# A change to a kernel

A Trainium2 kernel in Tile for eight cores. Each change is traced through the code before it is run; then its result is given, and at the end why.

## The kernel

This version passes the check below.

~~~python
import math
import numpy as np
from concourse import bass, mybir
from concourse.libnrt import (
    PhysicalAddress,
    get_dma_mask_from_physical,
    logical_to_physical_core_id,
)
F32 = mybir.dt.float32
F16 = mybir.dt.float16
I32 = mybir.dt.int32
BF16 = mybir.dt.bfloat16
I16 = mybir.dt.int16
AF = mybir.ActivationFunctionType
OP = mybir.AluOpType
AX = mybir.AxisListType
ET = mybir.EngineType
EPS = 1e-5
CORES = ("core_a", "core_b", "hbm")
def input_shard_spec():
    return {"L0_attn_values": (CORES, None, None)}
GAIN = 16.0
def _attn_table():
    stds = np.array([1.0, 2.0, 4.0, 8.0])
    p = np.arange(128)[:, None]
    tab = np.zeros((128, 4, 257), np.float64)
    for j, s in enumerate(stds):
        even = 2 * (p - np.arange(128)[None, :]) + s
        odd = 2 * (p - np.arange(129)[None, :]) + 1 + s
        dist = np.concatenate([even, odd], axis=1)
        tab[:, j, :] = GAIN * np.exp(-0.5 * (dist / s) ** 2) / (s * math.sqrt(2.0 * math.pi))
    return tab.astype(np.float16).reshape(128, 4 * 257)
def kernel(tc, ins, outs):
    nc = tc.nc
    out = outs[0]
    v, s, g, pe = nc.vector, nc.scalar, nc.gpsimd, nc.tensor
    tab_d = nc.inline_tensor(_attn_table(), "gauss")
    engines = {ET.PE, ET.Activation, ET.DVE, ET.Pool, ET.SP}
    with (
        tc.sbuf_pool(name="c", bufs=1) as C,
        tc.psum_pool(name="ps", bufs=1) as PS,
        tc.manual_schedule(engines=engines),
    ):
        def sb(name, shape, dt=F32):
            return C.tile(shape, dt, name=name)
        def ps(name, bank, shape, dt=F32):
            return PS.tile(shape, dt, name=name, tag=f"b{bank}")
        x = sb("x", [128, 2, 128], BF16)
        nc.sync.dma_start(
            out=x[:].rearrange("p t d -> p (t d)"),
            in_=ins["L0_attn_values"][0].rearrange("(p t) d -> p (t d)", t=2),
        )
        win = sb("win", [128, 128], BF16)
        s.dma_start(out=win[:], in_=ins["L0_attn_input_weights"][:, :])
        tab = sb("tab", [128, 4, 257], F16)
        nc.sync.dma_start(out=tab[:].rearrange("p j c -> p (j c)"), in_=tab_d[:, :])
        wout = sb("wout", [128, 128], BF16)
        nc.sync.dma_start(out=wout[:], in_=ins["L0_attn_output_weight"][:, :])
        ones = sb("ones", [128, 128], BF16)
        v.memset(ones[:], 1.0)
        eps_t = {}
        for i, val in enumerate((EPS, EPS * EPS)):
            eps_t[val] = sb(f"eps{i}", [128, 1])
            v.memset(eps_t[val][:], val)
        prm = sb("prm", [128, 4, 128], BF16)
        v.memset(prm[:], 0.0)
        gep = sb("gep", [128, 2, 128], BF16)
        v.memset(gep[:], 0.0)
        b1 = sb("b1", [128, 512], BF16)
        v.memset(b1[:], 0.0)
        nc.sync.dma_start(out=prm[0:8, 1, :], in_=ins["L0_ffn_ln_g"][:, :])
        w1 = sb("w1", [128, 8, 512], BF16)
        w2 = sb("w2", [128, 8, 4, 128], BF16)
        w1d = ins["L0_ffn_W1"].rearrange("e d f -> d e f")
        w2d = ins["L0_ffn_W2"].rearrange("e (m c) d -> m e (c d)", c=4)
        for h in range(4):
            es = slice(2 * h, 2 * h + 2)
            nc.sync.dma_start(out=w1[:, es, :], in_=w1d[:, es, :])
        for h in range(4):
            es = slice(2 * h, 2 * h + 2)
            nc.sync.dma_start(out=w2[:, es].rearrange("m e c d -> m e (c d)"), in_=w2d[:, es, :])
        warm = sb("warm", [128, 1])
        s.activation(warm[:], ones[:, 0:1], AF.Abs_reciprocal_sqrt)
        ident = sb("ident", [128, 128], BF16)
        g.affine_select(ident[:], ones[:], [[-1, 128]], OP.is_equal, 0.0, base=0, channel_multiplier=1)
        ident16 = sb("ident16", [128, 128], F16)
        g.affine_select(ident16[:], ones[:], [[-1, 128]], OP.is_equal, 0.0, base=0, channel_multiplier=1)
        g.dma_start(out=prm[0:8, 0, :], in_=ins["L0_ffn_centroids"][:, :])
        g.dma_start(out=b1[0:8, :], in_=ins["L0_ffn_b1"][:, :])
        g.dma_start(out=prm[0:8, 2, :], in_=ins["L0_ffn_ln_b"][:, :])
        g.dma_start(out=prm[0:8, 3, :], in_=ins["L0_ffn_b2"][:, :])
        cmat = sb("cmat", [128, 128], BF16)
        g.tensor_scalar(cmat[:], ident[:], 1.0, -1.0 / 128, OP.mult, OP.add)
        tri = sb("tri", [128, 128], BF16)
        g.affine_select(tri[:], ones[:], [[1, 128]], OP.is_gt, 0.0, base=0, channel_multiplier=-1)
        base3 = sb("base3", [128, 2, 8], BF16)
        g.iota(base3[:], [[0, 2], [2, 8]], base=0, channel_multiplier=0, allow_small_or_imprecise_dtypes=True)
        first8 = sb("first8", [128, 2, 8])
        g.iota(first8[:], [[0, 2], [-1, 8]], base=8, channel_multiplier=0, allow_small_or_imprecise_dtypes=True)
        woutp = sb("woutp", [128, 128], BF16)
        g.tensor_copy(
            woutp[:].rearrange("o (j a e) -> o j a e", j=4, a=2),
            wout[:].rearrange("o (a j e) -> o j a e", a=2, j=4),
        )
        codeT = sb("codeT", [128, 4])
        g.iota(codeT[0:64, :], [[512, 4]], base=0, channel_multiplier=1, allow_small_or_imprecise_dtypes=True)
        g.iota(codeT[64:128, :], [[512, 4]], base=256, channel_multiplier=1, allow_small_or_imprecise_dtypes=True)
        code = sb("code", [128, 512], I16)
        g.iota(code[:].rearrange("p (a b) -> p a b", a=8), [[256, 8], [1, 64]], base=0, channel_multiplier=0)
        zj = ps("zj", 7, [128, 4, 128])
        def stats(src, name):
            st = sb(name, [128, 2, 3])
            v.bn_stats(st[:].rearrange("p a b -> p (a b)"), src)
            return st
        def rsqrt(st, name, mul=1.0, eps=EPS):
            r = sb(name, [128, 2])
            s.activation(r[:], st[:, :, 2], AF.Abs_reciprocal_sqrt, bias=eps_t[eps][:], scale=mul / 128)
            return r
        st1 = stats(x[:].rearrange("p t d -> p d t"), "st1")
        xm = sb("xm", [128, 2, 128], F16)
        for t in range(2):
            v.tensor_scalar(xm[:, t], x[:, t], st1[:, t, 1:2], 1.0 / GAIN, OP.subtract, OP.mult)
        r1 = rsqrt(st1, "r1")
        tpw = ps("tpw", 2, [128, 2, 128], BF16)
        pe.transpose(tpw[:, 0, :], win[:], ident[:])
        winT = sb("winT", [128, 128], BF16)
        s.activation(
            winT[:].rearrange("i (j a e) -> i j a e", j=4, a=2),
            tpw[:, 0, :].rearrange("i (a j e) -> i j a e", a=2, j=4),
            AF.Copy,
        )
        xnT = [sb(f"xnT{t}", [128, 128], F16) for t in range(2)]
        tpn = [ps(f"tpn{t}", t, [128, 128], F16) for t in range(2)]
        pe.transpose(tpn[0][:], xm[:, 0, :], ident16[:])
        pe.transpose(tpn[1][:], xm[:, 1, :], ident16[:])
        v.tensor_copy(xnT[0][:], tpn[0][:])
        s.copy(xnT[1][:], tpn[1][:])
        v_ps = [ps(f"v_ps{t}", 3 + t, [128, 128]) for t in range(2)]
        pe.matmul(v_ps[0][:], lhsT=xnT[0][:], rhs=winT[:], start=True, stop=True)
        cc_ps = ps("cc_ps", 1, [128, 5, 8])
        pe.matmul(cc_ps[:, 0, :], lhsT=prm[:, 0, :], rhs=ident[:, 0:8], start=True, stop=True)
        pe.matmul(v_ps[1][:], lhsT=xnT[1][:], rhs=winT[:], start=True, stop=True)
        cTr = sb("cTr", [128, 8], BF16)
        s.copy(cTr[:], cc_ps[:, 0, :])
        vh = [sb(f"vh{t}", [128, 128], F16) for t in range(2)]
        v.tensor_scalar(vh[0][:], v_ps[0][:], r1[:, 0:1], None, OP.mult)
        s.activation(vh[1][:], v_ps[1][:], AF.Copy, scale=r1[:, 1:2])
        pe.matmul(zj[:, 0, 0:8], lhsT=prm[:, 1, :], rhs=ident[:, 0:8], start=True, stop=True)
        pe.transpose(tpw[:, 1, :], woutp[:], ident[:])
        woutT = sb("woutT", [128, 128], BF16)
        s.copy(woutT[:], tpw[:, 1, :])
        pe.matmul(cc_ps[:, 1, :], lhsT=cmat[:], rhs=cTr[:], start=True, stop=True)
        cT = sb("cT", [128, 2, 8], BF16)
        v.tensor_copy(cT[:, 0, :], cc_ps[:, 1, :])
        v.tensor_tensor(cT[:, 1, :], cc_ps[:, 1, :], cT[:, 0, :], OP.subtract)
        gT = sb("gT", [128, 8])
        v.tensor_copy(gT[:], zj[:, 0, 0:8])
        w1g = sb("w1g", [128, 8, 512], BF16)
        def gain(e, eng, cs=slice(0, 512)):
            if eng is s:
                s.activation(w1g[:, e, cs], w1[:, e, cs], AF.Copy, scale=gT[:, e : e + 1])
            else:
                eng.tensor_scalar(w1g[:, e, cs], w1[:, e, cs], gT[:, e : e + 1], None, OP.mult)
        lo, hi = slice(0, 256), slice(256, 512)
        gain(3, g, lo)
        at_ps = [ps(f"at_ps{t}", 5 + t, [128, 128]) for t in range(2)]
        def mix(kb):
            for t in range(2):
                for j in range(4):
                    off = 0 if t == kb else (129 if kb == 0 else 128)
                    pe.matmul(
                        at_ps[t][32 * j : 32 * j + 32, :],
                        lhsT=vh[kb][:, 32 * j : 32 * j + 32],
                        rhs=tab[:, j, off : off + 128],
                        start=kb == 0, stop=kb == 1, tile_position=(0, 32 * j), skip_group_check=True,
                    )
        mix(0)
        mix(1)
        ah = [sb(f"ah{t}", [128, 128], F16) for t in range(2)]
        v.tensor_copy(ah[0][:], at_ps[0][:])
        s.copy(ah[1][:], at_ps[1][:])
        gain(1, s)
        w1gv = w1g[:].rearrange("d e (m c) -> d e c m", c=4)
        w1v = w1[:].rearrange("d e (m c) -> d e c m", c=4)
        b1v = b1[:].rearrange("e (m c) -> e c m", c=4)
        h_ps, hps = {}, {}
        def onehot(e, n):
            return ident[:, e : e + 1].to_broadcast([128, n])
        def bias_b(pair, chunks=(0, 1, 2, 3)):
            if chunks[0] > 0:
                pass
            elif pair < 3:
                hp = ps(f"h_ps{pair}", (3, 4, 2)[pair], [128, 4, 2, 64])
                h_ps[pair] = [hp[:, f] for f in range(4)]
                hps[pair] = hp
            else:
                hp = hps[3] = ps("h_ps3", 1, [128, 2, 2, 64])
                hp6 = hps[4] = ps("h_ps4", 6, [128, 2, 2, 64])
                h_ps[pair] = [hp[:, 0], hp[:, 1]] + [hp6[:, f] for f in range(2)]
            for f in chunks:
                pe.matmul(
                    h_ps[pair][f], lhsT=b1v[:, f, :],
                    rhs=ident[:, 2 * pair : 2 * pair + 2].unsqueeze(2).to_broadcast([128, 2, 64]),
                    start=f == 0 or (pair == 3 and f == 2), stop=False, skip_group_check=True,
                )
        def bias_l(pair, which=(0, 1)):
            for i in which:
                e = 2 * pair + i
                for f in range(4):
                    pe.matmul(
                        h_ps[pair][f][:, i], lhsT=w1v[:, e, f, :], rhs=bTh[:, e : e + 1].to_broadcast([128, 64]),
                        start=False, stop=False, skip_group_check=True,
                    )
        bias_b(0, (0, 1))
        for i in range(2):
            pe.matmul(cc_ps[:, 2, :], lhsT=woutp[:], rhs=cT[:, i, :], start=i == 0, stop=i == 1)
        wc = sb("wc", [128, 8], F16)
        v.tensor_copy(wc[:], cc_ps[:, 2, :])
        gain(0, v)
        a_ps = ps("a_ps", 0, [128, 2, 128])
        for t in range(2):
            pe.matmul(a_ps[:, t], lhsT=ah[t][:], rhs=woutT[:], start=True, stop=True)
        bias_b(0, (2, 3))
        l1_ps = ps("l1_ps", 5, [128, 2, 8])
        for t in range(2):
            for i in range(2):
                pe.matmul(l1_ps[:, t, :], lhsT=xnT[t][:], rhs=cT[:, i, :], start=i == 0, stop=i == 1)
        l2_ps = ps("l2_ps", 6, [128, 2, 8])
        for t in range(2):
            pe.matmul(l2_ps[:, t, :], lhsT=ah[t][:], rhs=wc[:], start=True, stop=True)
        pe.matmul(cc_ps[:, 4, :], lhsT=prm[:, 2, :], rhs=ident[:, 0:8], start=True, stop=True)
        l1 = sb("l1", [128, 2, 8])
        s.activation(l1[:], l1_ps[:], AF.Copy, scale=GAIN)
        l2 = sb("l2", [128, 2, 8])
        s.copy(l2[:], l2_ps[:])
        st2 = stats(a_ps[:].rearrange("p t d -> p d t"), "st2")
        bTh = sb("bTh", [128, 8], BF16)
        s.copy(bTh[:], cc_ps[:, 4, :])
        ra = rsqrt(st2, "ra")
        bT = sb("bT", [128, 8])
        s.copy(bT[:], cc_ps[:, 4, :])
        gain(2, v)
        gain(3, v, hi)
        gain(4, s)
        gain(6, s)
        bias_b(1)
        bias_l(0)
        bias_l(1)
        lg = sb("lg", [128, 2, 8])
        g.tensor_tensor(lg[:], l2[:], ra[:].unsqueeze(2).to_broadcast([128, 2, 8]), OP.mult)
        g.tensor_tensor(lg[:], lg[:], l1[:], OP.add)
        gain(5, g, lo)
        x2p = sb("x2p", [128, 2, 128])
        for t in range(2):
            v.scalar_tensor_tensor(x2p[:, t], a_ps[:, t], ra[:, t : t + 1], x[:, t], OP.mult, OP.add)
        mx = sb("mx", [128, 2])
        v.tensor_reduce(mx[:], lg[:], AX.X, OP.max)
        st3 = stats(x2p[:].rearrange("p t d -> p d t"), "st3")
        ge = gep[:, :, 0:8]
        v.tensor_tensor(ge, lg[:], mx[:].unsqueeze(2).to_broadcast([128, 2, 8]), OP.is_ge)
        bias_b(2)
        rk_ps = ps("rk_ps", 5, [128, 2, 8])
        pe.matmul(rk_ps[:], lhsT=ones[:], rhs=base3[:], start=True, stop=False, skip_group_check=True)
        pe.matmul(rk_ps[:, 0:2, :], lhsT=tri[:], rhs=ge, start=False, stop=False, skip_group_check=True)
        pe.matmul(rk_ps[:, 1, :], lhsT=ones[:, 0:128], rhs=ge[:, 0, :], start=False, stop=True, skip_group_check=True)
        cnt_ps = ps("cnt_ps", 1, [128, 8])
        for t in range(2):
            pe.matmul(cnt_ps[:], lhsT=ones[:, 0:128], rhs=ge[:, t, :], start=t == 0, stop=t == 1)
        rx = rsqrt(st3, "rx", 1.0 + EPS, EPS * EPS)
        cnt = sb("cnt", [128, 8])
        s.copy(cnt[:], cnt_ps[:])
        nm3 = sb("nm3", [128, 2])
        g.tensor_scalar(nm3[:], st3[:, :, 1], -1.0, 0.0, OP.mult, OP.add)
        tk = sb("tk", [128, 2, 128], BF16)
        xc = sb("xc", [128, 128])
        sl = sb("sl", [128, 2, 8])
        slot = sb("slot", [128, 2])
        v.tensor_scalar(xc[:], x2p[:, 0], st3[:, 0, 1:2], None, OP.subtract)
        for t in range(2):
            v.tensor_tensor_reduce(sl[:, t], rk_ps[:, t], ge[:, t], 1.0, 0.0, OP.mult, OP.add, slot[:, t : t + 1])
        s.activation(tk[:, 0], xc[:], AF.Copy, scale=rx[:, 0:1])
        g.tensor_scalar(tk[:, 1], x2p[:, 1], nm3[:, 1:2], rx[:, 1:2], OP.add, OP.mult)
        rt = rsqrt(st3, "rt")
        s16 = sb("s16", [128, 2], F16)
        s.copy(s16[:], slot[:])
        gain(5, s, hi)
        P = sb("P", [128, 2, 512], BF16)
        for cs in (lo, hi):
            for t in range(2):
                v.tensor_scalar(P[:, t, cs], code[:, cs], slot[:, t : t + 1], None, OP.is_equal)
        bias_l(2)
        bias_b(3)
        xs_ps = [ps(f"xs_ps{i}", 5 * i, [128, 4, 64]) for i in range(2)]
        def gather(i, t):
            pe.matmul(xs_ps[i][:].rearrange("p a b -> p (a b)"), lhsT=tk[:, t], rhs=P[:, t, 256 * i : 256 * i + 256], start=t == 0, stop=t == 1)
        gather(0, 0)
        gather(0, 1)
        for t in range(2):
            pe.matmul(zj[:, 2 + t], lhsT=gep[:, t, :], rhs=ident[:], start=t == 0, stop=True, skip_group_check=True)
        for t in range(2):
            pe.matmul(zj[:, t], lhsT=s16[:, t : t + 1].to_broadcast([128, 128]), rhs=ident16[:], start=False, stop=True, skip_group_check=True)
        gather(1, 0)
        gather(1, 1)
        bias_l(3)
        rowge = sb("rowge", [128, 512], F16)
        s.copy(rowge[:], zj[:].rearrange("p t n -> p (t n)"))
        row, geT = rowge[:, 0:256], rowge[:, 256:512]
        xs = sb("xs", [128, 8, 64], BF16)
        S = sb("S", [128, 4, 256], BF16)
        def scat(b, eng):
            eng.tensor_scalar(S[:, b], row, codeT[:, b : b + 1], None, OP.is_equal)
        tr = sb("tr", [128, 2, 128], BF16)
        for t in range(2):
            g.tensor_scalar(tr[:, t], x2p[:, t], nm3[:, t : t + 1], rt[:, t : t + 1], OP.add, OP.mult)
        scat(2, g)
        scat(3, g)
        for i in range(2):
            es = slice(2 * i, 2 * i + 2)
            v.tensor_copy(xs[:, es], xs_ps[0][:, es])
        v.tensor_copy(xs[:, 4:8], xs_ps[1][:])
        gain(7, v)
        scat(0, v)
        x2 = sb("x2", [128, 2, 128])
        mr = sb("mr", [128, 2])
        g.tensor_tensor(mr[:], st2[:, :, 1], ra[:], OP.mult)
        g.tensor_scalar(mr[:], mr[:], -1.0, 0.0, OP.mult, OP.add)
        for t in range(2):
            g.tensor_scalar(x2[:, t], x2p[:, t], mr[:, t : t + 1], 1.0, OP.add, OP.mult)
        h = sb("h", [128, 4, 4, 2, 64], BF16)
        y_ps = [ps(f"y_ps{i}", (0, 5, 3, 4)[i], [128, 128]) for i in range(4)]
        y = sb("y", [128, 4, 128], BF16)
        for e in range(8):
            if e == 6:
                for t in range(2):
                    pe.matmul(zj[:, t], lhsT=geT[:, 128 * t : 128 * t + 128], rhs=prm[:, 3, :], start=t == 0, stop=False, skip_group_check=True)
                for t in range(2):
                    pe.matmul(zj[:, t], lhsT=ident[:], rhs=tr[:, t], start=False, stop=False, skip_group_check=True)
            for f in range(4):
                pe.matmul(h_ps[e // 2][f][:, e % 2], lhsT=w1gv[:, e, f, :], rhs=xs[:, e, :], start=False, stop=True, skip_group_check=True)
        def h_src(b, lo, hi):
            if b < 3:
                return hps[b][:, lo:hi]
            return hps[3 + lo // 2][:]
        def relu_act(b, lo=0, hi=4):
            s.activation(h[:, b, lo:hi], h_src(b, lo, hi), AF.Relu)
        def relu_dve(b, lo=0, hi=4):
            v.tensor_scalar(h[:, b, lo:hi], h_src(b, lo, hi), 0.0, None, OP.max)
        relu_act(0)
        relu_dve(1)
        relu_act(2)
        relu_dve(3, 0, 2)
        full = sb("full", [128, 8])
        total = sb("total", [128, 1])
        flag = sb("flag", [128, 1], I32)
        v.scalar_tensor_tensor(full[:], cnt[:], 64.0, cnt[:], OP.is_gt, OP.add, accum_out=total[:])
        scat(1, v)
        v.tensor_scalar(flag[:], total[:], 256.0, None, OP.not_equal)
        relu_act(3, 2, 4)
        for b in range(4):
            for f in range(4):
                for i in range(2):
                    e = 2 * b + i
                    pe.matmul(
                        y_ps[b][64 * i : 64 * i + 64, :], lhsT=h[:, b, f, i, :], rhs=w2[:, e, f, :],
                        start=f == 0, stop=f == 3, tile_position=(0, 64 * i), skip_group_check=True,
                    )
        for b, copy in enumerate((s.copy, s.copy, s.copy, s.copy)):
            copy(y[:, b], y_ps[b][:])
        z_ps = zj[:, 0:2]
        for b in range(4):
            for t in range(2):
                pe.matmul(z_ps[:, t], lhsT=S[:, b, 128 * t : 128 * t + 128], rhs=y[:, b], start=False, stop=t == 1 and b == 3, skip_group_check=True)
        over = nc.values_load(flag[0:1, 0:1], engines=[ET.PE, ET.Activation, ET.DVE], min_val=0, max_val=1)
        with tc.If(over != 0):
            cand = sb("cand", [128, 2, 8])
            v.tensor_tensor(cand[:], ge, first8[:], OP.mult)
            top = sb("top", [128, 2])
            v.tensor_reduce(top[:], cand[:], AX.X, OP.max)
            one = sb("one", [128, 2, 8])
            v.tensor_tensor(one[:], cand[:], top[:].unsqueeze(2).to_broadcast([128, 2, 8]), OP.is_ge)
            xn_ps = ps("xnf_ps", 0, [128, 2, 128], BF16)
            for t in range(2):
                pe.transpose(xn_ps[:, t, :], tk[:, t, :], ident[:])
            xnf = sb("xnf", [128, 256], BF16)
            s.copy(xnf[:], xn_ps[:].rearrange("p t d -> p (t d)"))
            zf = sb("zf", [128, 2, 128])
            v.tensor_copy(zf[:], tr[:])
            for e in range(8):
                xg = sb(f"xg{e % 2}", [128, 256], BF16)
                s.activation(xg[:], xnf[:], AF.Identity, bias=bT[:, e : e + 1], scale=gT[:, e : e + 1])
                hf = sb(f"hf{e % 2}", [128, 4, 256], BF16)
                for k in range(2):
                    hf_ps = ps(f"hf_ps{e}{k}", 1 + k, [128, 2, 256])
                    for i in range(2):
                        f = 2 * k + i
                        pe.matmul(hf_ps[:, i], lhsT=b1v[:, f, :], rhs=onehot(e, 256), start=i == 0, stop=False, skip_group_check=True)
                        pe.matmul(hf_ps[:, i], lhsT=w1v[:, e, f, :], rhs=xg[:], start=False, stop=True, skip_group_check=True)
                    s.activation(hf[:, 2 * k : 2 * k + 2], hf_ps[:], AF.Relu)
                yf_ps = ps(f"yf_ps{e}", 3, [128, 2, 128])
                for t in range(2):
                    pe.matmul(yf_ps[:, t], lhsT=onehot(e, 128), rhs=prm[:, 3, :], start=t == 0, stop=False, skip_group_check=True)
                    for f in range(4):
                        pe.matmul(yf_ps[:, t], lhsT=hf[:, f, 128 * t : 128 * t + 128], rhs=w2[:, e, f, :], start=False, stop=f == 3, skip_group_check=True)
                for t in range(2):
                    v.scalar_tensor_tensor(zf[:, t], yf_ps[:, t], one[:, t, e : e + 1], zf[:, t], OP.mult, OP.add)
            v.tensor_copy(z_ps[:], zf[:])
        st4 = stats(z_ps[:].rearrange("p t d -> p d t"), "st4")
        rz = rsqrt(st4, "rz")
        u = sb("u", [128, 2, 128])
        res = sb("res", [128, 2, 128], BF16)
        for t in range(2):
            v.tensor_scalar(u[:, t], z_ps[:, t], st4[:, t, 1:2], None, OP.subtract)
        for t in range(2):
            v.scalar_tensor_tensor(res[:, t], u[:, t], rz[:, t : t + 1], x2[:, t], OP.mult, OP.add)
        recv = [C.tile([128, n, 256], BF16, name=f"recv{i}") for i, n in enumerate((3, 4))]
        first = (1, 4, 8)
        outv = out.rearrange("r (p t) d -> p r (t d)", t=2)
        mine = res[:].rearrange("p t d -> p (t d)")
        s.dma_start(out=outv[:, 0], in_=mine)
        with tc.collective(replica_groups=[list(range(8))], shared_outs=[r[:] for r in recv], sems=2) as coll:
            for arm in tc.SwitchCoreId([ET.Pool, ET.SP], n=512):
                rank = arm.logical % 8
                root = logical_to_physical_core_id(arm.logical - rank, arm.node_id_4 & 1, trn_type="TRN2")
                if rank == 0:
                    coll.wait_entry_barrier(synchronizes=[r[:] for r in recv])
                    for i, got in enumerate(coll.sems):
                        inc = 0
                        for r in range(first[i], first[i + 1]):
                            src = logical_to_physical_core_id(arm.logical + r, arm.node_id_4 & 1, trn_type="TRN2")
                            inc += bin(get_dma_mask_from_physical(src, arm.pa.phys)).count("1")
                        coll.wait_inc(got, inc, acquire=[recv[i][:]])
                    for i in range(2):
                        nc.sync.dma_start(out=outv[:, first[i] : first[i + 1]], in_=recv[i][:])
                else:
                    i = int(rank >= first[1])
                    dst = PhysicalAddress.from_phys(root)
                    coll.remote_dma(
                        recv[i][:, rank - first[i]], mine,
                        remote_sem=coll.sems[i], pid=dst.pnc, routing_id=dst.rid,
                        dma_engine_mask=get_dma_mask_from_physical(arm.pa.phys, root),
                    )
~~~

## The check

Each version is built for the chip and then run in the instruction-level simulator with its race detector on. The run must end, and the outputs must be finite and agree with the reference within bounds. A version can fail by a data race, a semaphore race, a deadlock, NaN or inf, wrong values, a read of memory that it has not written, or a refusal by the build. The simulator fills memory that was never written with NaN and refuses most reads of bytes that still belong to an earlier tile. Tile gives a tile its slot at its first write; tiles of one tag take their slots in the order in which the code first writes them, while other ready work may be reordered; a deadlock over slots is found when the kernel is built.

## Change 1, to the kernel above

~~~diff
--- before.py
+++ after.py
@@ -68,6 +68,7 @@
         v.memset(gep[:], 0.0)
         b1 = sb("b1", [128, 512], BF16)
         v.memset(b1[:], 0.0)
+        s.dma_start(out=b1[0:8, :], in_=ins["L0_ffn_b1"][:, :])
         nc.sync.dma_start(out=prm[0:8, 1, :], in_=ins["L0_ffn_ln_g"][:, :])
         w1 = sb("w1", [128, 8, 512], BF16)
         w2 = sb("w2", [128, 8, 4, 128], BF16)
@@ -86,7 +87,6 @@
         ident16 = sb("ident16", [128, 128], F16)
         g.affine_select(ident16[:], ones[:], [[-1, 128]], OP.is_equal, 0.0, base=0, channel_multiplier=1)
         g.dma_start(out=prm[0:8, 0, :], in_=ins["L0_ffn_centroids"][:, :])
-        g.dma_start(out=b1[0:8, :], in_=ins["L0_ffn_b1"][:, :])
         g.dma_start(out=prm[0:8, 2, :], in_=ins["L0_ffn_ln_b"][:, :])
         g.dma_start(out=prm[0:8, 3, :], in_=ins["L0_ffn_b2"][:, :])
         cmat = sb("cmat", [128, 128], BF16)
@@ -135,52 +135,6 @@
         pe.transpose(tpn[1][:], xm[:, 1, :], ident16[:])
         v.tensor_copy(xnT[0][:], tpn[0][:])
         s.copy(xnT[1][:], tpn[1][:])
-        v_ps = [ps(f"v_ps{t}", 3 + t, [128, 128]) for t in range(2)]
-        pe.matmul(v_ps[0][:], lhsT=xnT[0][:], rhs=winT[:], start=True, stop=True)
-        cc_ps = ps("cc_ps", 1, [128, 5, 8])
-        pe.matmul(cc_ps[:, 0, :], lhsT=prm[:, 0, :], rhs=ident[:, 0:8], start=True, stop=True)
-        pe.matmul(v_ps[1][:], lhsT=xnT[1][:], rhs=winT[:], start=True, stop=True)
-        cTr = sb("cTr", [128, 8], BF16)
-        s.copy(cTr[:], cc_ps[:, 0, :])
-        vh = [sb(f"vh{t}", [128, 128], F16) for t in range(2)]
-        v.tensor_scalar(vh[0][:], v_ps[0][:], r1[:, 0:1], None, OP.mult)
-        s.activation(vh[1][:], v_ps[1][:], AF.Copy, scale=r1[:, 1:2])
-        pe.matmul(zj[:, 0, 0:8], lhsT=prm[:, 1, :], rhs=ident[:, 0:8], start=True, stop=True)
-        pe.transpose(tpw[:, 1, :], woutp[:], ident[:])
-        woutT = sb("woutT", [128, 128], BF16)
-        s.copy(woutT[:], tpw[:, 1, :])
-        pe.matmul(cc_ps[:, 1, :], lhsT=cmat[:], rhs=cTr[:], start=True, stop=True)
-        cT = sb("cT", [128, 2, 8], BF16)
-        v.tensor_copy(cT[:, 0, :], cc_ps[:, 1, :])
-        v.tensor_tensor(cT[:, 1, :], cc_ps[:, 1, :], cT[:, 0, :], OP.subtract)
-        gT = sb("gT", [128, 8])
-        v.tensor_copy(gT[:], zj[:, 0, 0:8])
-        w1g = sb("w1g", [128, 8, 512], BF16)
-        def gain(e, eng, cs=slice(0, 512)):
-            if eng is s:
-                s.activation(w1g[:, e, cs], w1[:, e, cs], AF.Copy, scale=gT[:, e : e + 1])
-            else:
-                eng.tensor_scalar(w1g[:, e, cs], w1[:, e, cs], gT[:, e : e + 1], None, OP.mult)
-        lo, hi = slice(0, 256), slice(256, 512)
-        gain(3, g, lo)
-        at_ps = [ps(f"at_ps{t}", 5 + t, [128, 128]) for t in range(2)]
-        def mix(kb):
-            for t in range(2):
-                for j in range(4):
-                    off = 0 if t == kb else (129 if kb == 0 else 128)
-                    pe.matmul(
-                        at_ps[t][32 * j : 32 * j + 32, :],
-                        lhsT=vh[kb][:, 32 * j : 32 * j + 32],
-                        rhs=tab[:, j, off : off + 128],
-                        start=kb == 0, stop=kb == 1, tile_position=(0, 32 * j), skip_group_check=True,
-                    )
-        mix(0)
-        mix(1)
-        ah = [sb(f"ah{t}", [128, 128], F16) for t in range(2)]
-        v.tensor_copy(ah[0][:], at_ps[0][:])
-        s.copy(ah[1][:], at_ps[1][:])
-        gain(1, s)
-        w1gv = w1g[:].rearrange("d e (m c) -> d e c m", c=4)
         w1v = w1[:].rearrange("d e (m c) -> d e c m", c=4)
         b1v = b1[:].rearrange("e (m c) -> e c m", c=4)
         h_ps, hps = {}, {}
@@ -203,6 +157,55 @@
                     rhs=ident[:, 2 * pair : 2 * pair + 2].unsqueeze(2).to_broadcast([128, 2, 64]),
                     start=f == 0 or (pair == 3 and f == 2), stop=False, skip_group_check=True,
                 )
+        bias_b(0)
+        v_ps = [ps(f"v_ps{t}", 6 * t, [128, 128]) for t in range(2)]
+        pe.matmul(v_ps[0][:], lhsT=xnT[0][:], rhs=winT[:], start=True, stop=True)
+        cc_ps = ps("cc_ps", 1, [128, 5, 8])
+        pe.matmul(cc_ps[:, 0, :], lhsT=prm[:, 0, :], rhs=ident[:, 0:8], start=True, stop=True)
+        pe.matmul(v_ps[1][:], lhsT=xnT[1][:], rhs=winT[:], start=True, stop=True)
+        cTr = sb("cTr", [128, 8], BF16)
+        s.copy(cTr[:], cc_ps[:, 0, :])
+        vh = [sb(f"vh{t}", [128, 128], F16) for t in range(2)]
+        v.tensor_scalar(vh[0][:], v_ps[0][:], r1[:, 0:1], None, OP.mult)
+        s.activation(vh[1][:], v_ps[1][:], AF.Copy, scale=r1[:, 1:2])
+        pe.matmul(zj[:, 0, 0:8], lhsT=prm[:, 1, :], rhs=ident[:, 0:8], start=True, stop=True)
+        bias_b(1, (0,))
+        pe.transpose(tpw[:, 1, :], woutp[:], ident[:])
+        woutT = sb("woutT", [128, 128], BF16)
+        s.copy(woutT[:], tpw[:, 1, :])
+        pe.matmul(cc_ps[:, 1, :], lhsT=cmat[:], rhs=cTr[:], start=True, stop=True)
+        bias_b(1, (1,))
+        cT = sb("cT", [128, 2, 8], BF16)
+        v.tensor_copy(cT[:, 0, :], cc_ps[:, 1, :])
+        v.tensor_tensor(cT[:, 1, :], cc_ps[:, 1, :], cT[:, 0, :], OP.subtract)
+        gT = sb("gT", [128, 8])
+        v.tensor_copy(gT[:], zj[:, 0, 0:8])
+        w1g = sb("w1g", [128, 8, 512], BF16)
+        def gain(e, eng, cs=slice(0, 512)):
+            if eng is s:
+                s.activation(w1g[:, e, cs], w1[:, e, cs], AF.Copy, scale=gT[:, e : e + 1])
+            else:
+                eng.tensor_scalar(w1g[:, e, cs], w1[:, e, cs], gT[:, e : e + 1], None, OP.mult)
+        w1gv = w1g[:].rearrange("d e (m c) -> d e c m", c=4)
+        lo, hi = slice(0, 256), slice(256, 512)
+        gain(3, g, lo)
+        at_ps = [ps(f"at_ps{t}", 5 + t, [128, 128]) for t in range(2)]
+        def mix(kb):
+            for t in range(2):
+                for j in range(4):
+                    off = 0 if t == kb else (129 if kb == 0 else 128)
+                    pe.matmul(
+                        at_ps[t][32 * j : 32 * j + 32, :],
+                        lhsT=vh[kb][:, 32 * j : 32 * j + 32],
+                        rhs=tab[:, j, off : off + 128],
+                        start=kb == 0, stop=kb == 1, tile_position=(0, 32 * j), skip_group_check=True,
+                    )
+        mix(0)
+        mix(1)
+        ah = [sb(f"ah{t}", [128, 128], F16) for t in range(2)]
+        v.tensor_copy(ah[0][:], at_ps[0][:])
+        s.copy(ah[1][:], at_ps[1][:])
+        gain(1, s)
         def bias_l(pair, which=(0, 1)):
             for i in which:
                 e = 2 * pair + i
@@ -211,7 +214,7 @@
                         h_ps[pair][f][:, i], lhsT=w1v[:, e, f, :], rhs=bTh[:, e : e + 1].to_broadcast([128, 64]),
                         start=False, stop=False, skip_group_check=True,
                     )
-        bias_b(0, (0, 1))
+        bias_b(1, (2, 3))
         for i in range(2):
             pe.matmul(cc_ps[:, 2, :], lhsT=woutp[:], rhs=cT[:, i, :], start=i == 0, stop=i == 1)
         wc = sb("wc", [128, 8], F16)
@@ -220,7 +223,7 @@
         a_ps = ps("a_ps", 0, [128, 2, 128])
         for t in range(2):
             pe.matmul(a_ps[:, t], lhsT=ah[t][:], rhs=woutT[:], start=True, stop=True)
-        bias_b(0, (2, 3))
+        bias_b(2, (0, 1))
         l1_ps = ps("l1_ps", 5, [128, 2, 8])
         for t in range(2):
             for i in range(2):
@@ -243,7 +246,7 @@
         gain(3, v, hi)
         gain(4, s)
         gain(6, s)
-        bias_b(1)
+        bias_b(2, (2, 3))
         bias_l(0)
         bias_l(1)
         lg = sb("lg", [128, 2, 8])
@@ -258,17 +261,17 @@
         st3 = stats(x2p[:].rearrange("p t d -> p d t"), "st3")
         ge = gep[:, :, 0:8]
         v.tensor_tensor(ge, lg[:], mx[:].unsqueeze(2).to_broadcast([128, 2, 8]), OP.is_ge)
-        bias_b(2)
-        rk_ps = ps("rk_ps", 5, [128, 2, 8])
-        pe.matmul(rk_ps[:], lhsT=ones[:], rhs=base3[:], start=True, stop=False, skip_group_check=True)
+        bias_b(3)
+        bias_l(2, (0,))
+        rk_ps = ps("rk_ps", 5, [128, 3, 8])
+        pe.matmul(rk_ps[:, 0:2], lhsT=ones[:], rhs=base3[:], start=True, stop=False, skip_group_check=True)
         pe.matmul(rk_ps[:, 0:2, :], lhsT=tri[:], rhs=ge, start=False, stop=False, skip_group_check=True)
         pe.matmul(rk_ps[:, 1, :], lhsT=ones[:, 0:128], rhs=ge[:, 0, :], start=False, stop=True, skip_group_check=True)
-        cnt_ps = ps("cnt_ps", 1, [128, 8])
-        for t in range(2):
-            pe.matmul(cnt_ps[:], lhsT=ones[:, 0:128], rhs=ge[:, t, :], start=t == 0, stop=t == 1)
+        for t in range(2):
+            pe.matmul(rk_ps[:, 2], lhsT=ones[:], rhs=ge[:, t, :], start=False, stop=t == 1, skip_group_check=True)
+        for t in range(2):
+            pe.matmul(zj[:, 2 + t], lhsT=gep[:, t, :], rhs=ident[:], start=t == 0, stop=True, skip_group_check=True)
         rx = rsqrt(st3, "rx", 1.0 + EPS, EPS * EPS)
-        cnt = sb("cnt", [128, 8])
-        s.copy(cnt[:], cnt_ps[:])
         nm3 = sb("nm3", [128, 2])
         g.tensor_scalar(nm3[:], st3[:, :, 1], -1.0, 0.0, OP.mult, OP.add)
         tk = sb("tk", [128, 2, 128], BF16)
@@ -280,46 +283,47 @@
             v.tensor_tensor_reduce(sl[:, t], rk_ps[:, t], ge[:, t], 1.0, 0.0, OP.mult, OP.add, slot[:, t : t + 1])
         s.activation(tk[:, 0], xc[:], AF.Copy, scale=rx[:, 0:1])
         g.tensor_scalar(tk[:, 1], x2p[:, 1], nm3[:, 1:2], rx[:, 1:2], OP.add, OP.mult)
-        rt = rsqrt(st3, "rt")
         s16 = sb("s16", [128, 2], F16)
         s.copy(s16[:], slot[:])
-        gain(5, s, hi)
+        geT = sb("geT", [128, 256], BF16)
+        s.copy(geT[:], zj[:, 2:4].rearrange("p t n -> p (t n)"))
+        rt = rsqrt(st3, "rt")
+        cnt = sb("cnt", [128, 8])
+        s.copy(cnt[:], rk_ps[:, 2])
         P = sb("P", [128, 2, 512], BF16)
         for cs in (lo, hi):
             for t in range(2):
                 v.tensor_scalar(P[:, t, cs], code[:, cs], slot[:, t : t + 1], None, OP.is_equal)
-        bias_l(2)
-        bias_b(3)
+        bias_l(2, (1,))
+        bias_l(3, (0,))
         xs_ps = [ps(f"xs_ps{i}", 5 * i, [128, 4, 64]) for i in range(2)]
         def gather(i, t):
             pe.matmul(xs_ps[i][:].rearrange("p a b -> p (a b)"), lhsT=tk[:, t], rhs=P[:, t, 256 * i : 256 * i + 256], start=t == 0, stop=t == 1)
         gather(0, 0)
         gather(0, 1)
-        for t in range(2):
-            pe.matmul(zj[:, 2 + t], lhsT=gep[:, t, :], rhs=ident[:], start=t == 0, stop=True, skip_group_check=True)
+        bias_l(3, (1,))
         for t in range(2):
             pe.matmul(zj[:, t], lhsT=s16[:, t : t + 1].to_broadcast([128, 128]), rhs=ident16[:], start=False, stop=True, skip_group_check=True)
         gather(1, 0)
         gather(1, 1)
-        bias_l(3)
-        rowge = sb("rowge", [128, 512], F16)
-        s.copy(rowge[:], zj[:].rearrange("p t n -> p (t n)"))
-        row, geT = rowge[:, 0:256], rowge[:, 256:512]
+        row = sb("row", [128, 256], F16)
         xs = sb("xs", [128, 8, 64], BF16)
         S = sb("S", [128, 4, 256], BF16)
         def scat(b, eng):
-            eng.tensor_scalar(S[:, b], row, codeT[:, b : b + 1], None, OP.is_equal)
+            eng.tensor_scalar(S[:, b], row[:], codeT[:, b : b + 1], None, OP.is_equal)
         tr = sb("tr", [128, 2, 128], BF16)
         for t in range(2):
             g.tensor_scalar(tr[:, t], x2p[:, t], nm3[:, t : t + 1], rt[:, t : t + 1], OP.add, OP.mult)
+        for i in range(2):
+            es = slice(2 * i, 2 * i + 2)
+            s.copy(xs[:, es], xs_ps[0][:, es])
+        s.copy(row[:], zj[:, 0:2].rearrange("p t n -> p (t n)"))
         scat(2, g)
         scat(3, g)
+        gain(7, v)
+        gain(5, v, hi)
         for i in range(2):
-            es = slice(2 * i, 2 * i + 2)
-            v.tensor_copy(xs[:, es], xs_ps[0][:, es])
-        v.tensor_copy(xs[:, 4:8], xs_ps[1][:])
-        gain(7, v)
-        scat(0, v)
+            v.tensor_copy(xs[:, 4 + 2 * i : 6 + 2 * i], xs_ps[1][:, 2 * i : 2 * i + 2])
         x2 = sb("x2", [128, 2, 128])
         mr = sb("mr", [128, 2])
         g.tensor_tensor(mr[:], st2[:, :, 1], ra[:], OP.mult)
@@ -353,6 +357,7 @@
         total = sb("total", [128, 1])
         flag = sb("flag", [128, 1], I32)
         v.scalar_tensor_tensor(full[:], cnt[:], 64.0, cnt[:], OP.is_gt, OP.add, accum_out=total[:])
+        scat(0, v)
         scat(1, v)
         v.tensor_scalar(flag[:], total[:], 256.0, None, OP.not_equal)
         relu_act(3, 2, 4)
~~~

### Trace

1. The diff, hunk by hunk.
 - Hunks 1 and 2: the load of `b1[0:8, :]` moves from the GpSimd queue to `s.dma_start`, right after `v.memset(b1[:], 0.0)`.
 - Hunks 3 and 4: the block from `v_ps` to `gain(1, s)` moves below `bias_b`. `bias_b(0)` now precedes it, `v_ps` goes from banks 3 and 4 to `6 * t` (banks 0 and 6), and chunks 0 and 1 of `bias_b(1)` are inserted in it.
 - Hunks 5 to 7: `bias_b(1, (2, 3))`, `bias_b(2, (0, 1))` and `bias_b(2, (2, 3))` replace earlier bias calls.
 - Hunk 8: `bias_b(3)` and `bias_l(2, (0,))` come before `rk_ps`, which becomes `[128, 3, 8]` and absorbs `cnt_ps` (bank 1). The `gep` transposes into `zj[:, 2 + t]` move up, and the `cnt` copy leaves this spot.
 - Hunk 9: `geT` is a BF16 tile of its own, `row` an F16 tile, and `cnt` is copied from `rk_ps[:, 2]`. `rt`, `bias_l` and `gain(5, ., hi)` move. ACT copies `xs[:, 0:4]`, and DVE copies the rest in two pieces.
 - Hunk 10: `scat(0, v)` moves after `full`.

2. Is the b1 load legal and ordered? The memset is written before the DMA, so the DMA waits for DVE; that memset waits for nothing later on ACT. The Trainium skill's DMA page says a cast during DMA needs GpSimd, so the source must already be BF16. The declared dtype of `L0_ffn_b1` is not printed. `x`, `win`, `wout`, `w1`, `w2` and `L0_ffn_ln_g` all land in BF16 tiles from the SP or ACT queues, so a uniform BF16 input set is what the printed lines indicate. A little risk stays.

3. Do all names exist when first used? `bias_b(0)` runs after `b1v`, `h_ps, hps` and `ident`. `gain`, `w1g` and `gT` are defined before `gain(3, g, lo)`. `bias_l` is defined before `bias_l(0)`, and `bTh` is written before it runs. `row[:]` is read only in `scat`, first called after `s.copy(row[:], ...)`. `geT[:, 128 * t : ...]` is used at e == 6, after its copy. No reference to `rowge` or `cnt_ps` remains.

4. Chunk logic in `bias_b`. `bias_b(1, (0,))` has `chunks[0]` = 0 and creates `h_ps1` in bank 4; f = 0 has start. `(1,)` and `(2, 3)` take `pass`, with start False. For pair 2, `(0, 1)` creates bank 2 and `(2, 3)` continues. For pair 3, f = 0 starts bank 1 and f = 2 starts bank 6. The f = 0 matmul writes 128 partitions, so all four quadrants' bits are cleared and later chunks overwrite their clear columns. No other group starts in those banks meanwhile, which keeps each bias sum intact.

5. Bank occupants in write order, under one slot per tag.
 - b0: `tpn0`, `v_ps0`, `a_ps`, `xs_ps0`, `y_ps0`. `v_ps0` needs `xnT[0]`, whose copy is the last read of `tpn0`. `a_ps` waits for `vh[0]`, made on DVE without any later PE work.
 - b1: `tpn1`, `cc_ps`, `h_ps3`. The last reads of `cc_ps` are `bTh` and `bT`, written before `bias_b(3)` and fed by `cc_ps[:, 4, :]`, which PE issues earlier.
 - b2: `tpw`, `h_ps2`. The last read is `woutT`, which the `a_ps` matmuls need anyway.
 - b3 and b4: `h_ps0` and `h_ps1` now come first, then `y_ps2` and `y_ps3`.
 - b5: `at_ps0`, `l1_ps`, `rk_ps`, `xs_ps1`, `y_ps1`.
 - b6: `v_ps1`, `at_ps1`, `l2_ps`, `h_ps4`. `mix(0)` at t = 1 must now wait for `vh[1]` on ACT. ACT reaches it after `cTr`, which needs only `cc_ps[:, 0, :]`; PE issues that and `v_ps1` before the mix. No cycle.

6. Does `rk_ps` still hold the right sums? The first matmul has start on columns 0 to 15, which clears the bits of the whole bank. `tri` and `ones` accumulate there. For `rk_ps[:, 2]`, columns 16 to 23, t = 0 finds clear bits and overwrites; t = 1 adds. The counts equal the old `cnt_ps`. The PSUM page describes exactly this overwrite where a bit is clear.

7. Two readers of bank 5: DVE reads `rk_ps[:, t]`, ACT reads `rk_ps[:, 2]`. Could they collide? ACT issues `s.copy(s16[:], slot[:])` first, and `slot` comes from both DVE reductions, so the wait for `slot` has already put the DVE reads in the past. `gather(1, 0)` then takes bank 5 after the `cnt` copy, which waits for no later PE instruction.

8. `zj`, bank 7. `zj[:, 0, 0:8]` is read into `gT` long before. At its new place, `zj[:, 2]` starts with t = 0 and clears the bank; `zj[:, 3]` overwrites. `ge` is written before it on DVE, and the rest of `gep` is from the memset. ACT reads `zj[:, 2:4]` into `geT` while PE later writes `zj[:, t]` in the same bank. Can these overlap? The copy is written earlier in the same tile, and same-bank accesses by two engines within one tensor are serialised, so the `s16` matmuls wait for it. They also need `s16`, earlier on ACT. With clear bits, columns 0 to 255 are overwritten by the slots. `row` is read before the e == 6 start matmul.

9. New dtypes: `geT` holds 0 and 1, exact in BF16, and meets `prm` in BF16. `row` stays F16 as in `rowge`, so `scat` compares the same values.

10. `bias_l` calls: 0, 1, 2 `(0,)`, 2 `(1,)`, 3 `(0,)`, 3 `(1,)` cover experts 0 to 7 once each, each after its pair's `bias_b` and before the expert loop.

11. `xs`: ACT writes 0:2 and 2:4 from `xs_ps0`. DVE with i = 0 and 1 writes 4:6 and 6:8 from `xs_ps1` 0:2 and 2:4. All 8 experts are covered. `gain(5, v, hi)` and `gain(5, g, lo)` fill `w1g[:, 5]` before its matmul.

12. Cycles late on: ACT goes `geT`, `rt`, `cnt`, `xs` (needs `gather(0, .)`), `row` (needs the `s16` matmuls), then `relu_act(0)`. PE between these needs only `P`, `tk`, `s16` and the earlier ACT copies. GpSimd runs `tr`, which needs `rt`, then `scat(2)` after `row`. DVE runs `gain(7)`, `gain(5)`, the `xs` copies, then `relu_dve(1)`; its inputs come from ACT's earlier copies. `scat(0)` after `full` still precedes the `S` matmuls, and nothing in between reads `S[:, 0]`.

13. Weighing: no fault was found. The riskiest new access is the `geT` copy from bank 7 ahead of the `s16` matmuls, closed by `s.copy(geT[:], zj[:, 2:4]...)` standing before them on the same tile. The unprinted dtype of `L0_ffn_b1` leaves a small chance of refusal. The forecast is a pass.

Verdict before the run: it passes the check (chance of passing: 85 in 100).

### Result

The version passed the check.

## Why change 1 passed

A near version read memory that it had not written, or went out of bounds:

~~~text
concourse.bass_interp.WorkerFailure: Worker process crashed during simulation: 1 (exit code 1), 2 (exit code 1), 3 (exit code 1), 4 (exit code 1), 5 (exit code 1), 6 (exit code 1), 7 (exit code 1), 8 (exit code 1)
Worker 1 raised RuntimeError: Attempt to read data for sbuf tensor row_365 (id: 65) accessed memory that's uninitialized
(The other workers' errors are in this exception's `raised`, and on stderr.)
~~~

From that version to this one:

~~~diff
--- before.py
+++ after.py
@@ -315,10 +315,10 @@
         for t in range(2):
             g.tensor_scalar(tr[:, t], x2p[:, t], nm3[:, t : t + 1], rt[:, t : t + 1], OP.add, OP.mult)
-        scat(2, g)
-        scat(3, g)
         for i in range(2):
             es = slice(2 * i, 2 * i + 2)
             s.copy(xs[:, es], xs_ps[0][:, es])
         s.copy(row[:], zj[:, 0:2].rearrange("p t n -> p (t n)"))
+        scat(2, g)
+        scat(3, g)
         gain(7, v)
         gain(5, v, hi)
~~~

The easiest place to break was the new tile `row`. The change allocates it with `row = sb("row", [128, 256], F16)`, defines `scat` to read `row[:]`, and moves the filling copy after the `xs` copies on the Activation engine.

What keeps it right is text order. `s.copy(row[:], zj[:, 0:2].rearrange("p t n -> p (t n)"))` stands above `scat(2, g)` and `scat(3, g)`, the first readers; `scat(0, v)` and `scat(1, v)` come later still. Tile derives dependencies from the accesses in the order the code writes them, so these GpSimd reads wait for the copy.

The near version differs only in those two calls, written above the `xs` and `row` copies. There the reads have no earlier writer to depend on, and the later copy can only be ordered after them. Its message names the tile: "sbuf tensor row_365 (id: 65) accessed memory that's uninitialized". The message does not name the reader; it is likely `scat(2, g)`, the first in text. The deciding rule comes from the code and Tile's order tracking, and the message confirms the unwritten read.

In the kernel before the change, `s.copy(rowge[:], ...)` stood above every `scat` call.

On a chip. No chip run of this version is shown, and a pass in the simulator leaves that open.

The trace in hindsight. The forecast was right. Step 3 decided it: `row[:]` is read only in `scat`, "first called after" the copy. Step 13 nevertheless named the `geT` copy as the riskiest access, not `row`.

Step 12 is false in "its inputs come from ACT's earlier copies": `gain(7, v)` reads `gT`, written by `v.tensor_copy`, and `w1`, loaded by DMA; the DVE `xs` copies read `xs_ps1`, written by the gather matmuls. Its claim that PE "needs only `P`, `tk`, `s16` and the earlier ACT copies" also leaves out `w1`, loaded by DMA and read in `bias_l(3, (1,))`, and `ident16`, made on GpSimd and read by the `s16` matmuls; neither waits for later work.

Step 5's "Bank occupants in write order" leaves out the tiles in `tc.If`: `xnf_ps` (bank 0), `hf_ps` (banks 1 and 2) and `yf_ps` (bank 3).

Step 2 rested on a guess, since the dtype of `L0_ffn_b1` is not printed; the build accepted the load on the Activation queue.

To carry over. When a change splits off a new tile and moves its filling copy, check that the copy is still written above every call that reads the tile, including reads hidden in a helper such as `scat`.
